# A change to a kernel

A Trainium2 kernel in Tile for eight cores. Each change is traced through the code before it is run; then its result is given, and at the end why.

## The kernel

This version passes the check below. Lines that stand in the diff are not repeated here, as marked.

~~~python
import numpy as np
import ml_dtypes
import concourse.tile as tile
from concourse import mybir
from concourse.masks import make_identity
F = mybir.ActivationFunctionType
A = mybir.AluOpType
BF = mybir.dt.bfloat16
F32 = mybir.dt.float32
N = 1024
NT = 8
CH = 512
NC = 2
HID = 341
KC = (128, 128, 85)
PAD = 64
def input_shard_spec():
    return {"L0_attn_x": (("core_a", "core_b", "hbm"), None, None)}
def _rope_tables():
    d = 64
# ... lines 21 to 36 stand in the diff
    j = np.arange(128)[:, None]
    i = np.arange(64)[None]
# ... lines 39 to 54 stand in the diff
class K:
    def __init__(self, tc, ins, outs):
# ... lines 57 to 165 stand in the diff
        wT = P.tile([128, 4, 128], BF, name="wT")
        nc.vector.tensor_copy(wT[:].rearrange("p a b -> p (a b)"), pw[:])
        pc = self.ps.tile([128, 512], F32, name="pcw", tag="small")
# ... lines 169 to 202 stand in the diff
        self.since.append(bi.ins.name)
        return bi
    def gelu_op(self, bi):
        for n in self.since:
            self.tc.add_manual_dep(bi.ins, n, NOSYNC, reason="act table")
        self.gelus.append(bi.ins.name)
        return bi
    def table_back(self):
        pre = self.nc.scalar.preload_act_table_set(SET_LN_EXP)
        for n in self.gelus + self.since:
            self.tc.add_manual_dep(pre.ins, n, NOSYNC, reason="act table")
        self.pre, self.since, self.gelus = pre.ins.name, [], []
    def ln_rstd(self, xb):
        nc = self.nc
        ps = self.pb.tile([128, 2, CH], F32, name="lnps", tag="big")
        nc.tensor.matmul(ps[:, 0, :], self.cmat, xb, start=True, stop=True)
        sq = self.wk.tile([128, CH], BF, name="lnsq")
        nc.scalar.activation(sq[:], ps[:, 0, :], F.Square)
        for qt in range(4):
            nc.tensor.matmul(ps[:, 1, qt:qt + 1], sq[:, qt * 128:(qt + 1) * 128], self.mean[:, 0:1], start=True, stop=True)
        lg = self.wk.tile([128, 4], F32, name="lnlg")
        self.ln_exp(nc.scalar.activation(lg[:], ps[:, 1, 0:4], F.Ln, bias=self.eps[:]))
        r = self.wk.tile([128, 4], BF, name="lnr")
        self.ln_exp(nc.scalar.activation(r[:], lg[:], F.Exp, scale=-0.5))
        return ps, r
    def bcast_tok(self, out, r):
        for qt in range(4):
            self.nc.tensor.matmul(out[:, qt * 128:(qt + 1) * 128], r[:, qt:qt + 1].broadcast_to([128, 128]), self.ident, start=True, stop=True)
    def layernorm(self, out, xb):
        nc = self.nc
        ps, r = self.ln_rstd(xb)
        xc = self.wk.tile([128, CH], F32, name="lnxc", bufs=1)
        nc.scalar.copy(xc[:], ps[:, 0, :])
        self.bcast_tok(ps[:, 1, :], r)
        nc.vector.tensor_tensor(out, ps[:, 1, :], xc[:], A.mult)
    def ln_uncentered(self, out, xb):
# ... lines 239 to 315 stand in the diff
                        nc.tensor.matmul(o[64 * half:64 * half + 64, a, p * 65:p * 65 + 65], pts[p][:, a, wi * 64:wi * 64 + 64], vt[:, b, 2 * p + a, :], start=True, stop=True)
            ov = o[:, :, 0:260].rearrange("p a (h e) -> p a h e", e=65)
            rd = self.stat[:, idx, b, :].rearrange("p (a h) -> p a h", a=2)
            nc.vector.reciprocal(rd, ov[:, :, :, 64])
            on = self.wk.tile([128, 512], BF, name="on", bufs=2)
            nc.vector.tensor_tensor(on[:].rearrange("p (h a e) -> p a h e", h=4, a=2), ov[:, :, :, 0:64],
                                    rd.unsqueeze(3).broadcast_to([128, 2, 4, 64]), A.mult)
            tr = self.ps.tile([128, 512], BF, name="tr", tag="small")
            for p in range(4):
                nc.tensor.transpose(tr[:, p * 128:(p + 1) * 128], on[:, p * 128:(p + 1) * 128], self.ident)
# ... lines 326 to 358 stand in the diff
    def attention(self, x1, x2):
        nc = self.nc
        P = self.cp
        scr = P.tile([128, 4 * N + NT * 129], BF, name="scr", tag="scr")
        xb, h, qT, kT = (scr[:, i * N:(i + 1) * N] for i in range(4))
        v = scr[:, 4 * N:].rearrange("p (a b) -> p a b", b=129)
        nc.gpsimd.memset(v[:, :, 128:129], 1.0)
        for c in range(NC):
            cs = slice(c * CH, c * CH + CH)
            nc.vector.tensor_copy(xb[:, cs], x1[:, cs])
            self.ln_uncentered(h[:, cs], xb[:, cs])
            pq = self.pb.tile([128, 2, CH], F32, name="apq", tag="big")
            for i, dst in enumerate((qT, kT)):
                nc.tensor.matmul(pq[:, i, :], self.wT[:, i, :], h[:, cs], start=True, stop=True)
                nc.scalar.activation(dst[:, cs], pq[:, i, :], F.Identity, bias=self.vec[:, 6 + i:7 + i])
            pv = self.ps.tile([128, 512], F32, name="apv", tag="small")
            for i in range(4):
                b = 4 * c + i
                nc.tensor.matmul(pv[:, i * 128:(i + 1) * 128], h[:, b * 128:(b + 1) * 128], self.wT[:, 2, :], start=True, stop=True)
            nc.vector.tensor_copy(v[:, 4 * c:4 * c + 4, 0:128], pv[:].rearrange("p (a b) -> p a b", b=128))
        self.astat = P.tile([128, NC, 4], F32, name="astat")
        for c in range(NC):
            cs = slice(c * CH, c * CH + CH)
            oa = self.pb.tile([128, 2, CH], F32, name="oa", tag="big")
            for kk in range(4):
                s = self.pb.tile([128, 2, CH], F32, name="as", tag="big")
# ... lines 385 to 399 stand in the diff
                    for qt in range(4):
                        nc.tensor.matmul(oa[:, qt // 2, (qt % 2) * 129:(qt % 2) * 129 + 129], pp[:, i, qt * 128:(qt + 1) * 128], v[:, b, :],
                                         start=(b == 0 and qt % 2 == 0), stop=(b == 7), skip_group_check=True)
            ov = oa[:, :, 0:258].rearrange("p a (q e) -> p a q e", e=129)
            rd = self.astat[:, c, :].rearrange("p (a q) -> p a q", a=2)
            nc.vector.reciprocal(rd, ov[:, :, :, 128])
            on = self.wk.tile([128, 512], BF, name="aon", tag="on", bufs=2)
            nc.vector.tensor_tensor(on[:].rearrange("p (a q e) -> p a q e", a=2, q=2), ov[:, :, :, 0:128],
                                    rd.unsqueeze(3).broadcast_to([128, 2, 2, 128]), A.mult)
            tr = self.ps.tile([128, 512], BF, name="atr", tag="small")
            for qt in range(4):
                nc.tensor.transpose(tr[:, qt * 128:(qt + 1) * 128], on[:, qt * 128:(qt + 1) * 128], self.ident)
            ob = self.wk.tile([128, CH], BF, name="aob", bufs=2)
            nc.scalar.activation(ob[:], tr[:], F.Identity, bias=self.vec[:, 8:9])
            po = self.ps.tile([128, CH], F32, name="apo", tag="small")
            nc.tensor.matmul(po[:], self.wT[:, 3, :], ob[:], start=True, stop=True)
            nc.vector.scalar_tensor_tensor(x2[:, cs], po[:], self.vec[:, 9:10], x1[:, cs], A.add, A.add)
        self.table_back()
    def ffn(self, xres, xout, f, first_bf=None):
        nc = self.nc
        y = self.ytile()
        for c in range(NC):
            cs = slice(c * CH, c * CH + CH)
            if first_bf is not None:
                xb = first_bf[:, cs]
            else:
                t = self.wk.tile([128, CH], BF, name="fxb", bufs=2)
                nc.vector.tensor_copy(t[:], xres[:, cs])
                xb = t[:]
            self.layernorm(y[:, cs], xb)
        stages = []
        for l in range(2):
            ym, yo = self.ytile(), self.ytile()
# ... lines 433 to 456 stand in the diff
            self.pre = nc.scalar.preload_act_table_set(SET_LN_EXP).ins.name
            self.setup()
            x0 = cp.tile([128, N], BF, name="x0")
            for c in range(NC):
                px = ps.tile([128, 512], BF, name="px", tag="small")
                for i in range(4):
                    nc.tensor.transpose(px[:, i * 128:(i + 1) * 128], self.xin[:, 4 * c + i, :], self.ident)
                nc.vector.tensor_copy(x0[:, c * CH:c * CH + CH], px[:])
            x1 = cp.tile([128, N], F32, name="x1", tag="x", bufs=2)
            x2 = cp.tile([128, N], F32, name="x2", tag="x", bufs=2)
            x3 = cp.tile([128, N], F32, name="x3", tag="x", bufs=2)
            idf = cp.tile([128, 128], F32, name="idf")
            nc.vector.tensor_copy(idf[:], self.ident)
# ... lines 470 to 476 stand in the diff
                    t = c * CH + i * 128
                    nc.tensor.transpose(pt[:, i * 128:(i + 1) * 128], x3[:, t:t + 128], idf[:])
                nc.vector.tensor_copy(mine[:, c * CH:c * CH + CH], pt[:])
            for c in range(NC):
                every = cp.tile([128, 8, CH], BF, name="every", tag="scr")
                with tc.collective(replica_groups=[list(range(8))], shared_outs=[every[:]], sems=1) as cc:
                    (recv,) = cc.sems
                    cc.remote_dma_broadcast_einops(every[:], mine[:, c * CH:c * CH + CH], remote_sem=recv, repeat="R p f -> S p R f")
                    cc.wait_inc(recv, 16, acquire=[every[:]])
                for r in range(8):
                    eng = (nc.sync, nc.scalar)[r % 2]
                    eng.dma_start(out=self.out[r, c * CH:c * CH + CH, :].rearrange("(n p) f -> p n f", p=128), in_=every[:, r, :].rearrange("p (n f) -> p n f", f=128))
def kernel(tc, ins, outs):
    K(tc, ins, outs).run()
~~~

## The check

Each version is built for the chip and then run in the instruction-level simulator with its race detector on. The run must end, and the outputs must be finite and agree with the reference within bounds. A version can fail by a data race, a semaphore race, a deadlock, NaN or inf, wrong values, a read of memory that it has not written, or a refusal by the build. The simulator fills memory that was never written with NaN and refuses most reads of bytes that still belong to an earlier tile. Tile gives a tile its slot at its first write; tiles of one tag take their slots in the order in which the code first writes them, while other ready work may be reordered; a deadlock over slots is found when the kernel is built.

## Change 1, to the kernel above

~~~diff
--- before.py
+++ after.py
@@ -21,16 +21,14 @@
     half = np.arange(0, d, 2, dtype=np.float64)
     inv = 1.0 / 10000.0 ** (half / d)
     t = np.arange(N, dtype=np.float64)
-    fr = np.concatenate([t[:, None] * inv[None]] * 2, -1)
+    fr = t[:, None] * inv[None]
     base = (half + 0.4 * d) / (1.4 * d)
     sc = base[None] ** ((t - N // 2) / 32.0)[:, None]
-    sc = np.concatenate([sc, sc], -1)
-    sg = np.concatenate([-np.ones(32), np.ones(32)])
     cos, sin = np.cos(fr), np.sin(fr)
-    tabs = [8 * cos * sc, 8 * sin * sc * sg, cos / sc, sin / sc * sg]
+    tabs = [8 * cos * sc, 8 * sin * sc, cos / sc, sin / sc]
     return np.stack([a.T for a in tabs], 1).astype(ml_dtypes.bfloat16)
 def _consts():
-    c = np.zeros((128, 6, 128), np.float32)
+    c = np.zeros((128, 5, 128), np.float32)
     c[:, 0] = np.eye(128)
     c[:, 1] = np.eye(128) - 1.0 / 128
     c[:, 2] = 1.0 / 128
@@ -39,16 +37,15 @@
     ok = np.where(j < 64, i <= j, i >= j - 64)
     c[:, 3, 0:64] = np.where(ok, 0.0, -1e30)
     c[:, 3, 64:128] = np.where(ok & (j >= 64), 0.0, -1e30)
-    for u in range(8):
-        for hf in range(2):
-            col = 32 * u + 2 * u + hf
-            c[64 * hf:64 * hf + 64, 4 + col // 128, col % 128] = 1.0
+    for g in range(4):
+        for h in range(4):
+            c[32 * h:32 * h + 32, 4, 32 * g + 4 * g + h] = 1.0
     return c.astype(ml_dtypes.bfloat16)
 def _selT():
-    s = np.zeros((16, 8, 128), np.float32)
-    for u in range(8):
-        s[2 * u, u, 0:64] = 1.0
-        s[2 * u + 1, u, 64:128] = 1.0
+    s = np.zeros((16, 4, 128), np.float32)
+    for g in range(4):
+        for h in range(4):
+            s[4 * g + h, g, 32 * h:32 * h + 32] = 1.0
     return s.astype(ml_dtypes.bfloat16)
 NOSYNC = mybir.DependencyInfo(mybir.DependencyClass.NoSync, mybir.DependencyReason.DATA)
 SET_LN_EXP = "natural_log_exp_and_others"
@@ -57,109 +54,108 @@
         self.tc, self.nc, self.ins, self.out = tc, tc.nc, ins, outs[0]
     def setup(self):
         nc, tc, ins = self.nc, self.tc, self.ins
-        P = self.cp
-        x = ins["L0_attn_x"]
-        self.xin = P.tile([128, NT, 128], BF, name="xin")
+        P, W = self.cp, self.wk
+        v = lambda k: ins["L0_" + k]
+        x = v("attn_x")
+        self.xin = P.tile([128, NT, 128], BF, name="xin", tag="io")
         nc.sync.dma_start(out=self.xin[:], in_=x[0].rearrange("(n p) f -> p n f", p=128))
-        cst = P.tile([128, 6, 128], BF, name="cst")
+        cst = P.tile([128, 5, 128], BF, name="cst")
         nc.scalar.dma_start(out=cst[:], in_=nc.inline_tensor(_consts(), name="cst_in")[:])
-        self.cst = cst
         self.ident, self.cmat, self.mean, self.mask = (cst[:, i, :] for i in range(4))
-        self.sel = cst[:, 4:6, :].rearrange("p a b -> p (a b)").rearrange("p (u m) -> p u m", m=32)
+        self.sel = cst[:, 4, :].rearrange("p (g m) -> p g m", m=32)
         self.eps = P.tile([128, 1], F32, name="eps")
         nc.vector.memset(self.eps[:], 1e-5)
-        self.wqk, self.wrot, self.wv, self.wo, self.w1, self.w2 = [], [], [], [], [], []
-        self.wqkv = []
-        for l in range(2):
-            w = P.tile([128, 1536], BF, name=f"wqkv{l}")
-            nc.sync.dma_start(out=w[:], in_=ins["L0_ffn_wqkv"][l])
-            self.wqkv.append(w)
-            if l == 0:
-                tb = P.tile([128, 4, N], BF, name="tb", tag="scr")
-                tin = nc.inline_tensor(_rope_tables(), name="rope_in")
-                nc.scalar.dma_start(out=tb[0:64], in_=tin[:])
-                nc.sync.dma_start(out=tb[64:128], in_=tin[:])
-        selT = P.tile([128, 4, 8, 128], BF, name="selT")
+        rows = P.tile([30, 128], BF, name="rows")
+        nc.vector.memset(rows[:], 0.0)
+        tb = P.tile([128, 4, N], BF, name="tb", tag="scr")
+        tin = nc.inline_tensor(_rope_tables(), name="rope_in")
+        wtmp = [W.tile([128, 1024], BF, name=f"wtmp{l}", tag="raw") for l in range(2)]
+        nc.sync.dma_start(out=wtmp[0][:], in_=v("ffn_wqkv")[0, :, 0:1024])
+        for i, (k, o) in enumerate((("ffn_q_scale", 0), ("ffn_q_scale", 32), ("ffn_k_scale", 0), ("ffn_k_scale", 32))):
+            nc.scalar.dma_start(out=rows[22 + 2 * i:24 + 2 * i, :].rearrange("r (a e) -> r a e", e=32),
+                                in_=v(k)[:, o:o + 32].unsqueeze(1).broadcast_to([2, 4, 32]))
+        for i in range(4):
+            (nc.sync if i % 2 else nc.scalar).dma_start(out=tb[32 * i:32 * i + 32], in_=tin[:])
+        for i, k in enumerate(("ffn_ln_g", "ffn_ln_b", "ffn_b2")):
+            nc.sync.dma_start(out=rows[2 * i:2 * i + 2, :], in_=v(k)[:, :])
+        for i, k in enumerate(("attn_bq", "attn_bk", "attn_bv", "attn_bo")):
+            nc.sync.dma_start(out=rows[6 + i:7 + i, :], in_=v(k).rearrange("(o f) -> o f", o=1))
+        bv = v("ffn_b1").rearrange("l (h f) -> (l h) f", h=2)
+        for j, m in enumerate(KC):
+            nc.sync.dma_start(out=rows[10 + 4 * j:14 + 4 * j, 0:m], in_=bv[:, 128 * j:128 * j + m])
+        selT = P.tile([128, 4, 4, 128], BF, name="selT")
         nc.gpsimd.memset(selT[:], 0.0)
         sin = nc.inline_tensor(_selT(), name="selT_in")
         for qt in range(4):
             nc.sync.dma_start(out=selT[32 * qt:32 * qt + 16, qt], in_=sin[:])
         self.selT = selT
-        rows = P.tile([30, 128], BF, name="rows")
-        nc.gpsimd.memset(rows[:], 0.0)
-        v = lambda k: ins["L0_" + k]
-        g = nc.gpsimd
-        g.dma_start(out=rows[22:24, 0:64], in_=v("ffn_q_scale")[:, :])
-        g.dma_start(out=rows[22:24, 64:128], in_=v("ffn_q_scale")[:, :])
-        g.dma_start(out=rows[24:26, 0:64], in_=v("ffn_k_scale")[:, :])
-        g.dma_start(out=rows[24:26, 64:128], in_=v("ffn_k_scale")[:, :])
-        for r0, k in ((26, "ffn_q_scale"), (28, "ffn_k_scale")):
-            for o in (0, 64):
-                g.dma_start(out=rows[r0:r0 + 2, o:o + 32], in_=v(k)[:, 32:64])
-                g.dma_start(out=rows[r0:r0 + 2, o + 32:o + 64], in_=v(k)[:, 0:32])
-        g.dma_start(out=rows[0:2, :], in_=v("ffn_ln_g")[:, :])
-        g.dma_start(out=rows[2:4, :], in_=v("ffn_ln_b")[:, :])
-        g.dma_start(out=rows[4:6, :], in_=v("ffn_b2")[:, :])
-        for i, k in enumerate(("attn_bq", "attn_bk", "attn_bv", "attn_bo")):
-            g.dma_start(out=rows[6 + i:7 + i, :], in_=v(k).rearrange("(o f) -> o f", o=1))
+        self.wv = P.tile([128, 2, 512], BF, name="wv")
+        nc.sync.dma_start(out=self.wv[:, 0, :], in_=v("ffn_wqkv")[0, :, 1024:1536])
+        self.wo = P.tile([128, 2, 4, 128], BF, name="wo")
+        self.w2 = P.tile([128, 2, 3, 128], BF, name="w2")
+        w1r = [W.tile([128, 2 * HID], BF, name=f"w1r{l}", tag="raw") for l in range(2)]
         for l in range(2):
-            for h in range(2):
-                r = 10 + l * 6 + h * 3
-                b = v("ffn_b1")[l:l + 1, h * HID:(h + 1) * HID]
-                g.dma_start(out=rows[r:r + 2, :], in_=b[:, 0:256].rearrange("o (j f) -> (o j) f", f=128))
-                g.dma_start(out=rows[r + 2:r + 3, 0:85], in_=b[:, 256:341])
+            if l == 1:
+                nc.sync.dma_start(out=wtmp[1][:], in_=v("ffn_wqkv")[1, :, 0:1024])
+                nc.sync.dma_start(out=self.wv[:, 1, :], in_=v("ffn_wqkv")[1, :, 1024:1536])
+            nc.sync.dma_start(out=self.wo[:, l], in_=v("ffn_wo")[l].rearrange("(k p) f -> p k f", p=128))
+            nc.sync.dma_start(out=w1r[l][:], in_=v("ffn_w1")[l])
+            nc.sync.dma_start(out=self.w2[:, l, 0:2, :], in_=v("ffn_w2")[l, 0:256, :].rearrange("(k p) f -> p k f", p=128))
+            nc.sync.dma_start(out=self.w2[0:85, l, 2, :], in_=v("ffn_w2")[l, 256:341, :])
+        wn = W.tile([128, 4, 128], BF, name="wn", tag="on")
+        for i, k in enumerate(("Wq", "Wk", "Wv", "Wo")):
+            nc.sync.dma_start(out=wn[:, i, :], in_=v("attn_" + k)[:, :])
         pv = self.ps.tile([128, 512], BF, name="pv", tag="small")
         nc.tensor.transpose(pv[:, 0:30], rows[:], self.ident[0:30, 0:30])
         vec = P.tile([128, 30], F32, name="vec")
         nc.vector.tensor_copy(vec[:], pv[:, 0:30])
         self.vec = vec
-        self.tab = []
+        self.wqk, self.tab = [], []
         for l in range(2):
-            w = self.wqkv[l]
-            r = P.tile([128, 1024], BF, name=f"wrot{l}")
-            rv = r[:].rearrange("p (h s e) -> p h s e", s=2, e=32)
-            wv = w[:, 0:1024].rearrange("p (h s e) -> p h s e", s=2, e=32)
-            nc.gpsimd.tensor_copy(rv[:, :, 0, :], wv[:, :, 1, :])
-            nc.gpsimd.tensor_copy(rv[:, :, 1, :], wv[:, :, 0, :])
-            self.wrot.append(r)
-            t = P.tile([128, 4, N], BF, name=f"tab{l}")
-            for i, col in enumerate((22 + l, 26 + l, 24 + l, 28 + l)):
-                nc.vector.tensor_scalar(t[:, i, :], tb[:, i, :], vec[:, col:col + 1], None, A.mult)
+            w = P.tile([128, 4, 2, 128], BF, name=f"wqk{l}")
+            for h in range(2):
+                nc.gpsimd.tensor_copy(w[:, :, h, :].rearrange("p g (j e) -> p g j e", e=32),
+                                      wtmp[l][:].rearrange("p (g j s e) -> p g j s e", j=4, s=2, e=32)[:, :, :, h, :])
+            self.wqk.append(w)
+            t = P.tile([128, 2, 2, 2, N], BF, name=f"tab{l}")
+            for qk in range(2):
+                for h in range(2):
+                    col = 22 + 4 * qk + 2 * h + l
+                    nc.vector.tensor_scalar(t[:, qk, 0, h, :], tb[:, 2 * qk, :], vec[:, col:col + 1], None, A.mult)
+                    nc.vector.tensor_scalar(t[:, qk, 1, h, :], tb[:, 2 * qk + 1, :], vec[:, col:col + 1], -1.0 if h else 1.0, A.mult, A.mult)
             self.tab.append(t)
+        self.vE = P.tile([128, NT, 8, 65], BF, name="vE")
+        self.vO = P.tile([128, NT, 8, 65], BF, name="vO")
+        nc.gpsimd.memset(self.vE[:, :, :, 64:65], 1.0)
+        nc.gpsimd.memset(self.vO[0:64, 0, :, :], 0.0)
+        self.kn = []
+        for g in range(2):
+            k = P.tile([128, 2, PAD + N], BF, name=f"kn{g}")
+            nc.gpsimd.memset(k[:, :, 0:PAD], 0.0)
+            self.kn.append(k)
+        self.w1 = []
+        lb = P.tile([128, 2], BF, name="lb")
+        nc.vector.tensor_copy(lb[:], vec[:, 2:4])
+        pb = self.ps.tile([128, 512], F32, name="pb", tag="small")
+        b1 = P.tile([128, 3, 4], F32, name="b1")
         for l in range(2):
-            wo = P.tile([128, 4, 128], BF, name=f"wo{l}")
-            nc.sync.dma_start(out=wo[:], in_=ins["L0_ffn_wo"][l].rearrange("(k p) f -> p k f", p=128))
-            self.wo.append(wo)
-            w1r = P.tile([128, 2 * HID], BF, name=f"w1r{l}")
-            nc.sync.dma_start(out=w1r[:], in_=ins["L0_ffn_w1"][l])
             w1 = P.tile([128, 2 * HID], BF, name=f"w1{l}")
-            w1s = self.wk.tile([128, 2 * HID], BF, name="w1s", tag="w1s", bufs=1)
-            nc.vector.tensor_scalar(w1s[:], w1r[:], vec[:, l:l + 1], None, A.mult)
+            w1s = W.tile([128, 2 * HID], BF, name="w1s", tag="raw")
+            nc.vector.tensor_scalar(w1s[:], w1r[l][:], vec[:, l:l + 1], None, A.mult)
             pc = self.pb.tile([128, 2, CH], F32, name="pc", tag="big")
             for i in range(2):
                 nc.tensor.matmul(pc[:, i, 0:HID], self.cmat, w1s[:, i * HID:(i + 1) * HID], start=True, stop=True)
             nc.vector.tensor_copy(w1[:].rearrange("p (a b) -> p a b", a=2), pc[:, :, 0:HID])
-            self.w1.append((w1, w1r))
-            w2 = P.tile([128, 3, 128], BF, name=f"w2{l}")
-            nc.sync.dma_start(out=w2[:, 0:2, :], in_=ins["L0_ffn_w2"][l, 0:256, :].rearrange("(k p) f -> p k f", p=128))
-            nc.sync.dma_start(out=w2[0:85, 2, :], in_=ins["L0_ffn_w2"][l, 256:341, :])
-            self.w2.append(w2)
-        lb = P.tile([128, 2], BF, name="lb")
-        nc.vector.tensor_copy(lb[:], vec[:, 2:4])
-        pb = self.ps.tile([128, 512], F32, name="pb", tag="small")
-        b1 = P.tile([128, 2, 6], F32, name="b1")
-        for l in range(2):
+            self.w1.append(w1)
             for h in range(2):
                 o = 0
                 for j, m in enumerate(KC):
-                    i = l * 6 + h * 3 + j
-                    nc.tensor.matmul(pb[0:m, i:i + 1], self.w1[l][1][:, h * HID + o:h * HID + o + m], lb[:, l:l + 1], start=True, stop=True)
-                    nc.vector.tensor_tensor(b1[0:m, l, h * 3 + j:h * 3 + j + 1], pb[0:m, i:i + 1], vec[0:m, 10 + i:11 + i], A.add)
+                    i = 4 * j + 2 * l + h
+                    nc.tensor.matmul(pb[0:m, i:i + 1], w1r[l][:, h * HID + o:h * HID + o + m], lb[:, l:l + 1], start=True, stop=True)
                     o += m
+        for j, m in enumerate(KC):
+            nc.vector.tensor_tensor(b1[0:m, j, :], pb[0:m, 4 * j:4 * j + 4], vec[0:m, 10 + 4 * j:14 + 4 * j], A.add)
         self.b1 = b1
-        wn = P.tile([128, 4, 128], BF, name="wn")
-        for i, k in enumerate(("Wq", "Wk", "Wv", "Wo")):
-            nc.scalar.dma_start(out=wn[:, i, :], in_=ins["L0_attn_" + k][:, :])
         pw = self.ps.tile([128, 512], BF, name="pw", tag="small")
         for i in range(4):
             nc.tensor.transpose(pw[:, i * 128:(i + 1) * 128], wn[:, i, :], self.ident)
@@ -169,34 +165,17 @@
         nc.tensor.matmul(pc[:, 0:384], self.cmat, wT[:, 0:3, :], start=True, stop=True)
         nc.vector.tensor_copy(wT[:, 0:3, :].rearrange("p a b -> p (a b)"), pc[:, 0:384])
         self.wT = wT
-        self.hT, self.kn, self.vE, self.vO, self.xs = [], [], [], [], []
-        for i in range(2):
-            h = P.tile([128, PAD + N], BF, name=f"hT{i}")
-            nc.gpsimd.memset(h[:, 0:PAD + 1], 0.0)
-            self.hT.append(h)
-            xs = P.tile([128, N], BF, name=f"xs{i}")
-            nc.gpsimd.memset(xs[:, 0:1], 0.0)
-            self.xs.append(xs)
-            ks = []
-            for p in range(4):
-                k = P.tile([128, PAD + N], BF, name=f"kn{i}{p}")
-                nc.gpsimd.memset(k[:, 0:PAD], 0.0)
-                ks.append(k)
-            self.kn.append(ks)
-            for nm, lst in (("vE", self.vE), ("vO", self.vO)):
-                if i == 1:
-                    lst.append(lst[0])
-                    continue
-                t = P.tile([128, NT, 8, 65], BF, name=f"{nm}{i}")
-                nc.gpsimd.memset(t[:, :, :, 64:65], 1.0)
-                lst.append(t)
         self.stat = P.tile([128, 4, NT, 8], F32, name="stat")
-    def shift_into(self, dst, off, y, c):
+    def shifted(self, y, c, name):
         nc = self.nc
         t0 = c * CH
-        s = max(t0, 1)
-        nc.vector.tensor_copy(dst[0:64, off + t0:off + t0 + CH], y[0:64, t0:t0 + CH])
-        nc.vector.tensor_copy(dst[64:128, off + s:off + t0 + CH], y[64:128, s - 1:t0 + CH - 1])
+        s = 0 if c else 1
+        d = self.wk.tile([128, CH], BF, name=name, bufs=2)
+        if c == 0:
+            nc.gpsimd.memset(d[64:128, 0:1], 0.0)
+        nc.vector.tensor_copy(d[0:64, :], y[0:64, t0:t0 + CH])
+        nc.vector.tensor_copy(d[64:128, s:], y[64:128, t0 + s - 1:t0 + CH - 1])
+        return d
     def ln_exp(self, bi):
         if self.pre is not None:
             self.tc.add_manual_dep(bi.ins, self.pre, NOSYNC, reason="act table")
@@ -239,77 +218,95 @@
         ps, r = self.ln_rstd(xb)
         self.bcast_tok(ps[:, 0, :], r)
         self.nc.vector.tensor_tensor(out, ps[:, 0, :], xb, A.mult)
-    def part_a(self, l, idx, yin, ymid, c):
-        nc = self.nc
-        par = idx % 2
-        hT, kn, vE, vO, xs = self.hT[par], self.kn[par], self.vE[par], self.vO[par], self.xs[par]
+    def part_a1(self, l, yin, c):
+        nc = self.nc
         t0 = c * CH
-        self.shift_into(hT, PAD, yin, c)
-        h = hT[:, PAD + t0:PAD + t0 + CH]
-        w, wr = self.wqkv[l], self.wrot[l]
+        h = self.shifted(yin, c, "h")
         tab = self.tab[l]
+        raws, sqs = {}, {}
+        for g in (2, 0, 3, 1):
+            pq = self.pb.tile([128, 2, CH], F32, name="pq", tag="big")
+            for s in range(2):
+                nc.tensor.matmul(pq[:, s, :], self.wqk[l][:, g, s, :], h[:], start=True, stop=True)
+            qs = self.wk.tile([128, 2, CH], BF, name="qs", bufs=2)
+            nc.scalar.copy(qs[:], pq[:])
+            tm = self.wk.tile([128, 2, 2, CH], BF, name="tm", bufs=2)
+            nc.vector.tensor_tensor(tm[:], qs[:].unsqueeze(1).broadcast_to([128, 2, 2, CH]), tab[:, g // 2, :, :, t0:t0 + CH], A.mult)
+            sq = self.wk.tile([128, 2, CH], BF, name="sq", bufs=5)
+            if g in (0, 3):
+                nc.gpsimd.tensor_tensor(sq[:], qs[:], qs[:], A.mult)
+            else:
+                nc.scalar.activation(sq[:], pq[:], F.Square)
+            raw = self.wk.tile([128, 2, CH], BF, name="raw", bufs=6)
+            nc.gpsimd.tensor_tensor(raw[:], tm[:, 0], tm[:, 1, ::-1, :], A.add)
+            raws[g], sqs[g] = raw, sq
+        vE, vO = self.vE, self.vO
+        b0 = 4 * c
+        for b in range(b0, b0 + 4):
+            pv = self.ps.tile([128, 512], F32, name="pvv", tag="small")
+            nc.tensor.matmul(pv[:], h[:, (b - b0) * 128:(b - b0 + 1) * 128], self.wv[:, l, :], start=True, stop=True)
+            nc.scalar.copy(vE[:, b, :, 0:64], pv[:].rearrange("p (h d) -> p h d", d=64))
+        lo = max(b0, 1)
+        nc.sync.dma_start(out=vO[0:64, lo:b0 + 4], in_=vE[64:128, lo - 1:b0 + 3])
+        nc.sync.dma_start(out=vO[64:128, b0:b0 + 4], in_=vE[0:64, b0:b0 + 4])
+        return raws, sqs
+    def part_a2(self, l, idx, rs, yin, ymid, c):
+        nc = self.nc
+        raws, sqs = rs
+        t0 = c * CH
+        kn = self.kn
         ss = self.ps.tile([128, 128], F32, name="ss", tag="small")
-        raws = []
-        for u in (4, 0, 5, 1, 6, 2, 7, 3):
-            pq = self.pb.tile([128, 2, CH], F32, name="pq", tag="big")
-            nc.tensor.matmul(pq[:, 0, :], w[:, u * 128:(u + 1) * 128], h, start=True, stop=True)
-            nc.tensor.matmul(pq[:, 1, :], wr[:, u * 128:(u + 1) * 128], h, start=True, stop=True)
-            sq = self.wk.tile([128, CH], BF, name="sq", bufs=3)
-            nc.scalar.activation(sq[:], pq[:, 0, :], F.Square)
-            for qt in range(4):
-                nc.tensor.matmul(ss[32 * qt:32 * qt + 32, :], self.sel[:, u, :], sq[:, qt * 128:(qt + 1) * 128], start=(u == 4), stop=(u == 3))
-            tm = self.wk.tile([128, 2, CH], BF, name="tm", bufs=3)
-            q2 = 2 * (u // 4)
-            nc.vector.tensor_tensor(tm[:], pq[:], tab[:, q2:q2 + 2, t0:t0 + CH], A.mult)
-            raw = self.wk.tile([128, CH], BF, name="raw", bufs=10)
-            nc.gpsimd.tensor_tensor(raw[:], tm[:, 0, :], tm[:, 1, :], A.add)
-            raws.append((u, raw))
+        order = (2, 0, 3, 1)
+        for g in order:
+            for s in range(2):
+                for qt in range(4):
+                    nc.tensor.matmul(ss[32 * qt:32 * qt + 32, :], self.sel[:, g, :], sqs[g][:, s, qt * 128:(qt + 1) * 128],
+                                     start=(g == 2 and s == 0), stop=(g == 1 and s == 1))
         s0 = self.wk.tile([128, 128], F32, name="s0", bufs=2)
         nc.vector.tensor_scalar(s0[:], ss[:], 1e-24, None, A.max)
         s1 = self.wk.tile([128, 128], F32, name="s1", bufs=2)
         self.ln_exp(nc.scalar.activation(s1[:], s0[:], F.Ln))
         r = self.wk.tile([128, 128], BF, name="r", bufs=2)
         self.ln_exp(nc.scalar.activation(r[:], s1[:], F.Exp, scale=-0.5))
-        for b in range(4 * c, 4 * c + 4):
-            for dst, o in ((vE, 0), (vO, -64)):
-                pv = self.ps.tile([128, 512], F32, name="pvv", tag="small")
-                nc.tensor.matmul(pv[:], hT[:, PAD + b * 128 + o:PAD + b * 128 + o + 128], w[:, 1024:1536], start=True, stop=True)
-                nc.scalar.copy(dst[:, b, :, 0:64], pv[:].rearrange("p (h d) -> p h d", d=64))
         qn = {}
-        for u, raw in raws:
+        for g in order:
             rb = self.ps.tile([128, CH], F32, name="rb", tag="small")
             for qt in range(4):
-                nc.tensor.matmul(rb[:, qt * 128:(qt + 1) * 128], self.selT[:, qt, u, :], r[:], start=True, stop=True)
-            if u < 4:
-                q = self.wk.tile([128, CH], BF, name=f"qn{u}", bufs=2)
-                nc.vector.tensor_tensor(q[:], raw[:], rb[:], A.mult)
-                qn[u] = q
+                nc.tensor.matmul(rb[:, qt * 128:(qt + 1) * 128], self.selT[:, qt, g, :], r[:], start=True, stop=True)
+            if g < 2:
+                qn[g] = self.wk.tile([128, 2, CH], BF, name=f"qn{g}", bufs=2)
+                dst = qn[g][:]
             else:
-                nc.vector.tensor_tensor(kn[u - 4][:, PAD + t0:PAD + t0 + CH], raw[:], rb[:], A.mult)
+                dst = kn[g - 2][:, :, PAD + t0:PAD + t0 + CH]
+            nc.vector.tensor_tensor(dst, raws[g][:], rb[:].unsqueeze(1).broadcast_to([128, 2, CH]), A.mult)
         pts = []
-        for p in range(4):
-            sim = self.pb.tile([128, 2, CH], F32, name="sim", tag="big")
-            for a in range(2):
-                m0 = self.mask[:, 0:64].unsqueeze(1).broadcast_to([128, 8, 64])
-                sv = sim[:, a, :].rearrange("p (w i) -> p w i", i=64)
+        m0 = self.mask[:, 0:64].unsqueeze(1).broadcast_to([128, 8, 64])
+        for g in range(2):
+            sims = [self.pb.tile([128, 2, CH], F32, name="sim", tag="big") for _ in range(2)]
+            for j in range(4):
+                sv = sims[j // 2][:, j % 2, :].rearrange("p (w i) -> p w i", i=64)
                 if c == 0:
                     nc.tensor.matmul(sv[:, 0:1, :], self.ident, self.mask[:, 64:128], start=True, stop=False, skip_group_check=True)
                     nc.tensor.matmul(sv[:, 1:8, :], self.ident, m0[:, 1:8, :], start=False, stop=False, skip_group_check=True)
                 else:
                     nc.tensor.matmul(sv, self.ident, m0, start=True, stop=False, skip_group_check=True)
-                ro = slice(64 * a, 64 * a + 64)
-                for wi in range(8):
-                    kt = PAD + t0 + wi * 64 - 64
-                    nc.tensor.matmul(sim[:, a, wi * 64:wi * 64 + 64], kn[p][ro, kt:kt + 128], qn[p][ro, wi * 64:wi * 64 + 64], start=False, stop=(wi == 7), skip_group_check=True)
-            pt = self.wk.tile([128, 2, CH], BF, name=f"pt{p}", bufs=2)
-            self.ln_exp(nc.scalar.activation(pt[:], sim[:], F.Exp))
-            pts.append(pt)
+            for wi in range(8):
+                kt = PAD + t0 + wi * 64 - 64
+                for s in range(2):
+                    for j in range(4):
+                        ro = slice(32 * j, 32 * j + 32)
+                        nc.tensor.matmul(sims[j // 2][:, j % 2, wi * 64:wi * 64 + 64], kn[g][ro, s, kt:kt + 128], qn[g][ro, s, wi * 64:wi * 64 + 64],
+                                         start=False, stop=(wi == 7 and s == 1), skip_group_check=True, tile_position=(32 * j, 0))
+            for jp in range(2):
+                pt = self.wk.tile([128, 2, CH], BF, name="pt", bufs=5)
+                self.ln_exp(nc.scalar.activation(pt[:], sims[jp][:], F.Exp))
+                pts.append(pt)
         oT = self.wk.tile([128, 4, CH], BF, name="oT", bufs=2)
         for qt in range(4):
             b = 4 * c + qt
             o = self.pb.tile([128, 2, 512], F32, name="o", tag="big")
             for half in range(2):
-                vt = (vO, vE)[half]
+                vt = (self.vO, self.vE)[half]
                 wi = 2 * qt + half
                 for p in range(4):
                     for a in range(2):
@@ -326,33 +323,31 @@
             nc.scalar.copy(oT[:, :, qt * 128:(qt + 1) * 128], tr[:].rearrange("p (h t) -> p h t", t=128))
         pw = self.ps.tile([128, CH], F32, name="pwo", tag="small")
         for p in range(4):
-            nc.tensor.matmul(pw[:], self.wo[l][:, p, :], oT[:, p, :], start=(p == 0), stop=(p == 3))
+            nc.tensor.matmul(pw[:], self.wo[:, l, p, :], oT[:, p, :], start=(p == 0), stop=(p == 3))
         nc.vector.tensor_tensor(ymid[:, t0:t0 + CH], pw[:], yin[:, t0:t0 + CH], A.add)
     def part_b(self, l, idx, ymid, yout, c):
         nc = self.nc
-        par = idx % 2
-        xs = self.xs[par]
         t0 = c * CH
-        self.shift_into(xs, 0, ymid, c)
+        xs = self.shifted(ymid, c, "xs")
         h2 = self.wk.tile([128, CH], BF, name="h2", bufs=2)
-        self.ln_uncentered(h2[:], xs[:, t0:t0 + CH])
-        w1 = self.w1[l][0]
+        self.ln_uncentered(h2[:], xs[:])
+        w1 = self.w1[l]
         gs = []
         o = 0
         for j, m in enumerate(KC):
             ag = self.pb.tile([128, 2, CH], F32, name="ag", tag="big")
             nc.tensor.matmul(ag[0:m, 1, :], w1[:, HID + o:HID + o + m], h2[:], start=True, stop=True)
             nc.tensor.matmul(ag[0:m, 0, :], w1[:, o:o + m], h2[:], start=True, stop=True)
-            ge = self.wk.tile([128, CH], BF, name="ge", bufs=3)
-            self.gelu_op(nc.scalar.activation(ge[0:m, :], ag[0:m, 1, :], F.Gelu, bias=self.b1[0:m, l, 3 + j:4 + j]))
-            gg = self.wk.tile([128, CH], BF, name="gg", bufs=4)
-            nc.vector.scalar_tensor_tensor(gg[0:m, :], ag[0:m, 0, :], self.b1[0:m, l, j:j + 1], ge[0:m, :], A.add, A.mult)
+            ge = self.wk.tile([128, CH], BF, name="ge", bufs=2)
+            self.gelu_op(nc.scalar.activation(ge[0:m, :], ag[0:m, 1, :], F.Gelu, bias=self.b1[0:m, j, 2 * l + 1:2 * l + 2]))
+            gg = self.wk.tile([128, CH], BF, name="gg", bufs=3)
+            nc.vector.scalar_tensor_tensor(gg[0:m, :], ag[0:m, 0, :], self.b1[0:m, j, 2 * l:2 * l + 1], ge[0:m, :], A.add, A.mult)
             gs.append(gg)
             o += m
         self.table_back()
         p2 = self.ps.tile([128, CH], F32, name="pw2", tag="small")
         for j, m in enumerate(KC):
-            nc.tensor.matmul(p2[:], self.w2[l][0:m, j, :], gs[j][0:m, :], start=(j == 0), stop=(j == 2))
+            nc.tensor.matmul(p2[:], self.w2[0:m, l, j, :], gs[j][0:m, :], start=(j == 0), stop=(j == 2))
         nc.vector.scalar_tensor_tensor(yout[:, t0:t0 + CH], p2[:], self.vec[:, 4 + l:5 + l], ymid[:, t0:t0 + CH], A.add, A.add)
     def ytile(self):
         return self.yp.tile([128, N], F32, name="y", tag="y")
@@ -385,15 +380,15 @@
                 for i in range(2):
                     b = 2 * kk + i
                     nc.tensor.matmul(s[:, i, :], kT[:, b * 128:(b + 1) * 128], qT[:, cs], start=True, stop=True)
-                t1 = self.wk.tile([128, 2, CH], BF, name="t1", tag="pt0", bufs=2)
-                t2 = self.wk.tile([128, 2, CH], BF, name="t2", tag="pt1", bufs=2)
+                t1 = self.wk.tile([128, 2, CH], BF, name="t1", tag="pt", bufs=5)
+                t2 = self.wk.tile([128, 2, CH], BF, name="t2", tag="pt", bufs=5)
                 self.gelu_op(nc.scalar.activation(t1[:], s[:], F.Tanh, scale=0.5))
                 self.gelu_op(nc.scalar.activation(t2[:], s[:], F.Tanh))
-                uu = self.wk.tile([128, 2, CH], BF, name="uu", tag="pt2", bufs=2)
+                uu = self.wk.tile([128, 2, CH], BF, name="uu", tag="pt", bufs=5)
                 nc.vector.scalar_tensor_tensor(uu[:], t2[:], 1.5, t1[:], A.mult, A.add)
                 ww = self.wk.tile([128, 2, CH], F32, name="ww", tag="oT", bufs=2)
                 nc.vector.scalar_tensor_tensor(ww[:], s[:], 0.0, uu[:], A.max, A.add)
-                pp = self.wk.tile([128, 2, CH], BF, name="pp", tag="pt3", bufs=2)
+                pp = self.wk.tile([128, 2, CH], BF, name="pp", tag="pt", bufs=5)
                 self.gelu_op(nc.scalar.activation(pp[:], ww[:], F.Exp, scale=0.1))
                 for i in range(2):
                     b = 2 * kk + i
@@ -433,24 +428,28 @@
             for c in range(NC):
                 stages.append((l, c, y, ym, yo))
             y = yo
-        def fa(k):
+        a1 = {}
+        def fa1(k):
             l, c, yi, ym, yo = stages[k]
-            self.part_a(l, 2 * f + l, yi, ym, c)
+            a1[k] = self.part_a1(l, yi, c)
+        def fa2(k):
+            l, c, yi, ym, yo = stages[k]
+            self.part_a2(l, 2 * f + l, a1.pop(k), yi, ym, c)
         def fb(k):
             l, c, yi, ym, yo = stages[k]
             self.part_b(l, 2 * f + l, ym, yo, c)
             if l == 1:
                 cs = slice(c * CH, c * CH + CH)
                 nc.vector.scalar_tensor_tensor(xout[:, cs], yo[:, cs], 0.5, xres[:, cs], A.mult, A.add)
-        fa(0)
-        for k in range(1, 4):
-            fa(k)
-            fb(k - 1)
-        fb(3)
+        fa1(0), fa1(1)
+        fa2(0), fb(0)
+        fa2(1), fa1(2), fb(1)
+        fa2(2), fa1(3), fb(2)
+        fa2(3), fb(3)
     def run(self):
         nc, tc = self.nc, self.tc
         with tc.sbuf_pool(name="cp", bufs=1) as cp, tc.sbuf_pool(name="wk", bufs=2) as wk, \
-                tc.sbuf_pool(name="yp", bufs=4) as yp, \
+                tc.sbuf_pool(name="yp", bufs=3) as yp, \
                 tc.psum_pool(name="pb", bufs=3) as pb, tc.psum_pool(name="ps", bufs=2) as ps:
             self.cp, self.wk, self.yp, self.pb, self.ps = cp, wk, yp, pb, ps
             self.pre, self.since, self.gelus = None, [], []
@@ -470,7 +469,7 @@
             self.ffn(x0, x1, 0, first_bf=x0)
             self.attention(x1, x2)
             self.ffn(x2, x3, 1)
-            mine = cp.tile([128, NT * 128], BF, name="mine")
+            mine = cp.tile([128, NT * 128], BF, name="mine", tag="io")
             for c in range(NC):
                 pt = ps.tile([128, 512], F32, name="pxo", tag="small")
                 for i in range(4):
~~~

### Trace

1. Hunks in order.
- `_rope_tables`: 64 rows become 32, with no sign. `_consts`: 6 planes become 5. `_selT`: `[16,4,128]`.
- `setup`: DMAs move from gpsimd to sync/scalar. Tags `io`, `raw` and `on` gain tiles. `wqk`, `tab`, `kn` and `b1` are laid out anew.
- `shift_into` becomes `shifted`, with rotating tiles.
- `part_a` splits into `part_a1` and `part_a2`; scores use row tiles of 32 partitions.
- `part_b` takes the new indices; `ge` 2 and `gg` 3 slots.
- `attention`: four tags join as `pt`, 5 slots.
- `ffn`: new order of stages. `yp` has 3 slots. `mine` shares `io`.

2. Rope algebra. The view `"p (g j s e)"` makes column 256g+64j+32s+e, so g=0,1 are q heads 0..7, g=2,3 are k heads, and s is the half. `raw` is `tm[:, 0] + tm[:, 1, ::-1, :]`, so half 0 = x1·cos·scale_lo + tm[1,1]. With h=1, tm[1,1] = x2·sin·scale_hi·(-1.0). Half 1 gets x2·cos·scale_hi + x1·sin·scale_lo. The old code had -sin on half 0 with the swapped scale, the same numbers.
The column is `22 + 4 * qk + 2 * h + l`: q lo 22, q hi 24, k lo 26, k hi 28, matching `rows[22 + 2 * i:...]` for i=0..3. The four copies of 32 match `tb[32 * i:32 * i + 32]`.

3. Norm selectors. For g=3, h=3, `c[..., 4, 32*3+12+3]` is column 15 of that 32-wide block. `ss` row 32qt+15 sums 32 partitions of head 15, over s=0,1. `start` occurs at g=2, s=0 once per quadrant; all four quadrants get it. `selT` row 32qt+4g+h spreads to partitions 32h..32h+31. The rows 16..31 of a quadrant are zeros, raised to 1e-24, and meet zero rows of `selT`. Consistent and finite.

4. b1. `bv` row index is 2l+h; rows are 10+4j+2l+h, up to 21. `pb` column 4j+2l+h is written for 0:m in both trips of l, before the three adds read `pb[0:m, 4j:4j+4]`. `part_b` takes 2l+1 for the gate and 2l for the value, as the old h=1 and h=0.

5. Operand legality. Do the `rows` DMAs on HWDGE cast? The Trainium skill ties casts to gpsimd. The vectors' dtype is in no printed line; `attn_x` and all matrices were already loaded by sync or scalar into BF tiles, so bf16 is likely, yet this is open for the vectors. The gpsimd add and multiply read only SBUF: `tm` and `qs`. `tm` takes `qs` broadcast to three free dims, the depth that the `on` multiply has. The reversed dim of two has step -512 in the free axis, never across partitions. The multiply by `rb` has one PSUM input.

6. Row tiles. The Trainium skill warns that different row tiles may not write one PSUM bank at the same time. `sims[j // 2][:, j % 2, ...]` gives j=0,1,2,3 four separate 2 KiB banks, and `tile_position=(32 * j, 0)` agrees with `ro`. The mask matmul spans all rows and precedes these in the queue, sharing row groups with each of them. Only the mask has `start=True`, per bank; the c=0 second mask overwrites cleared bits. No bank is shared between row tiles.
Head of `pts[2g+jp][:, a]` is 4g+2jp+a = 2p+a, as `vt[:, b, 2 * p + a]` wants.

7. vO. For c=0, lo=1: `vO[0:64, 1:4]` from `vE[64:128, 0:3]`; c=1: blocks 4..7 from 3..6. The second DMA fills 64..127. The ones column comes across with width 65. `vO[0:64, 0]` is memset to zero and the window-0 mask makes its weights zero. The old `vO` held tokens 128b-64 onward: the same. Single buffering: `fa2(0)` reads layer 0 before `fa1(2)` writes layer 1 in code order, and `fa2(1)` before `fa1(3)`, which Tile orders. `kn` chunk 0 of layer 1 is written in `fa2(2)`, after `fa2(1)`.

8. `shifted`. c=0: partitions 64..127 get column 0 by memset and 1..511 from y 0..510. c=1: columns from 511..1022. All bytes are written. Chunk 1 of layer 1 needs `yo[511]` from `fb(0)` and the rest from `fb(1)`, both ahead of `fa1(3)`.

9. Slots in `raw`, the deepest place. `fa1(0), fa1(1)` make eight raws over `bufs=6`. Raw 7 waits for raw 1, whose reader is the first multiply of `fa2(0)`, later in the code. Does that reader need anything behind raw 7? It needs `ss`, `rb` (small), `s0`, `s1`, `r`. Small is preceded by the four `pvv` of `fa1(1)`, which use only `h` and `wv`. `sq` has 5 slots: number 6 waits for the `ss` matmuls of `fa2(0)`, which need only sq 1..4. `tm` 7 and 8 need raws 5 and 6, which have slots. `pq` 7 and 8 drain through `qs` and `sq`. No cycle.

10. Setup tiles of tag `raw` give no `bufs`, and the pool default is 2, while the later tile says 6. First writes are wtmp0, w1r0, wtmp1, w1r1, w1s0, w1s1. With six slots each has its own. With two, w1r1 would wait for w1r0, whose reader writes w1s0, behind w1r1 in the order: a build deadlock. The printed lines do not show how unequal counts of one tag combine; the six tiles exactly match 6.

11. Other slots. `y` with 3: ym1 is written in `fa2(2)` after y's last read in `fa2(1)`; yo1 in `fb(2)` after ym0's in `fb(1)`. `pt` with 5: per trip t2 takes the slot freed by uu's read, and pp's slot frees after its matmuls. In `part_a2` four live of 5. `big` with 3: two `sim` tiles at once, drained by Exp. `gg` 3 of 3 live. `io`: `xin` is last read by the `px` transposes, well before `mine`. All pass.

12. Space. `cp` grows by tables but loses `wrot`, `hT`, `xs` and the doubled `kn`: about 101 KB; `wk` about 84 KB; `yp` 12 KB. About 197 KB against roughly 213 KB usable. It fits.

13. Weighing. No index, bank or ordering fault was followed to a failure. The riskiest access is the eighth raw across `fa1(1)`/`fa2(0)`, closed by the `pvv` and `ss` independence. What stays open is the mixed slot count of `raw` (deadlock) and the unseen vector dtype (refusal). `qs` in bf16 costs slight precision only. The forecast is a pass.

Verdict before the run: it passes the check (chance of passing: 73 in 100).

### Result

The version was refused by the build.

~~~text
AssertionError: In a pool, same tags must have the same bufs, align_bytes and offset, but bufs 6 != 2 or align_bytes 32 != 32 or offset None != None for raw
~~~

## Trying a fix

Step 10 found this fault: `wtmp`, `w1r` and `w1s` carry `tag="raw"` with the pool default of 2, while `part_a1` asks for `bufs=6`. The message's 6 and 2 are these two counts. All three setup calls must state 6. Lowering `raw` itself to 2 would starve the eight tiles of `fa1(0), fa1(1)`.

~~~diff
--- before.py
+++ after.py
@@ -70,5 +70,5 @@
         tb = P.tile([128, 4, N], BF, name="tb", tag="scr")
         tin = nc.inline_tensor(_rope_tables(), name="rope_in")
-        wtmp = [W.tile([128, 1024], BF, name=f"wtmp{l}", tag="raw") for l in range(2)]
+        wtmp = [W.tile([128, 1024], BF, name=f"wtmp{l}", tag="raw", bufs=6) for l in range(2)]
         nc.sync.dma_start(out=wtmp[0][:], in_=v("ffn_wqkv")[0, :, 0:1024])
         for i, (k, o) in enumerate((("ffn_q_scale", 0), ("ffn_q_scale", 32), ("ffn_k_scale", 0), ("ffn_k_scale", 32))):
@@ -94,5 +94,5 @@
         self.wo = P.tile([128, 2, 4, 128], BF, name="wo")
         self.w2 = P.tile([128, 2, 3, 128], BF, name="w2")
-        w1r = [W.tile([128, 2 * HID], BF, name=f"w1r{l}", tag="raw") for l in range(2)]
+        w1r = [W.tile([128, 2 * HID], BF, name=f"w1r{l}", tag="raw", bufs=6) for l in range(2)]
         for l in range(2):
             if l == 1:
@@ -141,5 +141,5 @@
         for l in range(2):
             w1 = P.tile([128, 2 * HID], BF, name=f"w1{l}")
-            w1s = W.tile([128, 2 * HID], BF, name="w1s", tag="raw")
+            w1s = W.tile([128, 2 * HID], BF, name="w1s", tag="raw", bufs=6)
             nc.vector.tensor_scalar(w1s[:], w1r[l][:], vec[:, l:l + 1], None, A.mult)
             pc = self.pb.tile([128, 2, CH], F32, name="pc", tag="big")
~~~

All four calls of tag `raw` then agree on 6. The six setup tiles each get a slot, and the later eight raws follow as step 9 traced. The largest tile is 2048 bytes per partition, so `raw` takes 12 KiB, already within the roughly 197 KB total. Tags `on`, `oT` and `pt` have equal counts. The refusal may have hidden another in the reversed slice, the row tiles or the `rows` DMAs; a pass is still likelier. Chance of passing: 77 in 100.

The patched version passed the check.

The run confirms that one count of 6 for tag `raw` is accepted by the build, and that the rest of change 1 meets the check; the patched version was not run on a chip. The patch cures the fault for the check, and gives up no overlap and no part of the change. "Step 10 found this fault" goes too far: that step named the unequal counts, but left their effect open and foresaw a deadlock.

## Why change 1 failed

The assertion states the deciding rule: within a pool, tiles of one tag must have the same `bufs`, and an omitted `bufs` counts as the pool's default, here that of `wk`. The line in `part_a1` carries no `tag`, so its name serves as the tag. Before the change, the printed lines gave that tag one user, and the scratch tile stood apart with `tag="w1s", bufs=1`.

On a chip. The build refuses this version, so no program exists and nothing reaches a chip.

The trace in hindsight. Step 10 saw both counts but left them open: "The printed lines do not show how unequal counts of one tag combine; the six tiles exactly match 6." It weighed a pool of six against a pool of two and overlooked that the builder might refuse the mismatch. The fit of six tiles to six slots was taken as comfort. Step 13 kept the place only as a possible deadlock, and forecast a pass.

The deadlock that step 10 derived for two slots was not run, and its route is not certain: with slots given from a free pool, `w1r1` could take the one that the copies out of `wtmp1` free. Then `w1s0` would be the tile without a slot, since `w1r0` and `w1r1` hold both until `w1s0` and `w1s1` are written. It does not arise in the patched version, which has six. The open dtype doubt of step 5 is answered by the patched version, which keeps those DMAs and passes.

To carry over. When a change moves a tile into an existing tag, compare the `bufs`, `align_bytes` and `offset` of every tile call in that pool whose tag or default name matches, counting an omitted `bufs` as the pool's default. A mismatch is a refusal by the build, not a choice between the two values.
